# A change to a kernel

A Trainium2 kernel in raw Bass. Each change is traced through the code before it is run; then its result is given, and at the end why.

## The inputs

From the reference program:

~~~python
kernel_name = 'mk_adj_preln_d2_adj_256_02dfce'
_drawn_inputs = setup_inputs
def setup_inputs(seed: int = 0):
    np.random.seed(seed)
    _w = jnp.asarray
    def _rec_inputs():
        import jax
        import jax.numpy as jnp
        _gk = jax.random.key(seed)
        x = -0.000929 + 1 * jax.random.normal(jax.random.fold_in(_gk, 1), (8192, 256), jnp.float32)
        _a = jax.random.bernoulli(jax.random.fold_in(_gk, 2), 0.000488281, (8192, 8192))
        _a = jnp.logical_or(_a, jnp.swapaxes(_a, -1, -2))
        _a = jnp.logical_or(_a, jnp.eye(8192, dtype=bool))
        adj = _a.astype(jnp.int32)
        return x, adj
    x, adj = _rec_inputs()
    def _L0_gnn_setup():
        import jax, jax.numpy as jnp
        import numpy as np
        NEG_INF = -1000000000.0
        LEAKY_SLOPE = 0.2
        key = jax.random.key(seed)
        k1, k2, k3, k4 = jax.random.split(key, 4)
        N, F_IN, F_OUT = (4096, 256, 256)
        h = jax.random.normal(k1, (N, F_IN), dtype=jnp.float32)
        adj = jax.random.randint(k2, (N, N), 0, 2, dtype=jnp.int32)
        W = jax.random.normal(k3, (F_IN, F_OUT), dtype=jnp.float32) / np.sqrt(F_IN)
        a = jax.random.normal(k4, (2 * F_OUT,), dtype=jnp.float32) / np.sqrt(2 * F_OUT)
        return {'h': h, 'adj': adj, 'W': W, 'a': a}
    _L0_gnn_all = _L0_gnn_setup()
    _L0_gnn_in = {k: v for k, v in _L0_gnn_all.items() if k in ('W', 'a', )}
    del _L0_gnn_all
    def _L1_gnn_setup():
        import jax, jax.numpy as jnp
        import numpy as np
        N, D = (8192, 256)
        NEG_BIG = -9000000000000000.0
        key = jax.random.key(seed)
        k1, k2, k3 = jax.random.split(key, 3)
        h = jax.random.normal(k1, (N, D), dtype=jnp.float32)
        adj = jax.random.randint(k2, (N, N), 0, 2, dtype=jnp.int32)
        bound = np.sqrt(6.0 / (2 * D + 1)).astype(np.float32)
        a = jax.random.uniform(k3, (2 * D, 1), dtype=jnp.float32, minval=-bound, maxval=bound)
        return {'h': h, 'adj': adj, 'a': a}
    _L1_gnn_all = _L1_gnn_setup()
    _L1_gnn_in = {k: v for k, v in _L1_gnn_all.items() if k in ('a', )}
    del _L1_gnn_all
    return {
        "x": x,
        "adj": adj,
        "L0_gnn_W": _L0_gnn_in["W"],
        "L0_gnn_a": _L0_gnn_in["a"],
        "L1_gnn_a": _L1_gnn_in["a"],
    }
def setup_inputs(seed=0):
    import zlib
    import numpy as np
    out = dict(_drawn_inputs(seed))
    spreads = {}
    factors = {}
    for name, (base, spread) in spreads.items():
        noise = np.random.default_rng([zlib.crc32(name.encode()), seed]).standard_normal(out[name].shape)
        drawn = base * np.exp(spread * noise) if base else spread * noise
        out[name] = jnp.asarray(drawn.astype(out[name].dtype))
    for name, factor in factors.items():
        out[name] = (out[name] * factor).astype(out[name].dtype)
    return out
~~~

## The kernel

This version passes the check below. Parts that the changes do not touch are left out, as marked.

~~~python
import concourse.bass as bass
from concourse import mybir
from contextlib import ExitStack
import math
EDGE = 0.000488281
MOST = 24
ND = 18
def slot_counts(n, tiles, rows):
    p = 2 * EDGE - EDGE * EDGE
    chance = [math.exp(math.lgamma(n) - math.lgamma(k + 1) - math.lgamma(n - k) + k * math.log(p)
                       + (n - 1 - k) * math.log(1 - p)) for k in range(MOST)]
    counts = []
    for m in range(tiles):
        c = 1
        while c < MOST - 1:
            above = max(0.0, 1.0 - math.fsum(chance[:c + 1]))
            r = tiles * rows
            if r * above + 4 * math.sqrt(r * above * (1 - above)) + 1 <= rows * m:
                break
            c += 1
        counts.append(c)
    return counts
def word_place(t, blocks):
    k, q = divmod(t // 2, blocks)
    return q, (k & 1) * 4 + (k & 2) + k // 4, t % 2
def two_layer_graph_attention(nc, x, adj, w0, a0, a1, key_pos, ident, tri, caps, row_ids, self_pos, out):
    f32, f16 = mybir.dt.float32, mybir.dt.float16
    u16, i32 = mybir.dt.uint16, mybir.dt.int32
    f8, f8e5 = mybir.dt.float8e4, mybir.dt.float8e5
    bf16 = mybir.dt.bfloat16
    ALU = mybir.AluOpType
    ACT = mybir.ActivationFunctionType
    AX = mybir.AxisListType
    RMAX = bass.bass_isa.ReduceOp.max
    P = 128
    N, D = x.shape
    T = N // P
    EPS = 1e-5
    SLOPE0 = 0.2
    SLOPE1 = 0.01
    VS = 2048.0
    BITS = 16
    WPB = P // BITS
    HALF = BITS // 2
    PAIR = 0x0101
    ROW = D + 2
    DV = D + 1
    Q = 4
    QC = N // Q
    QB = QC // P
    XC = 8
    EDGES = [0, 2, XC // 2] + list(range(XC, N // P + 1, XC))
    NCH = len(EDGES) - 1
    TAKE = 24
    XB = 4
    LAG = 5
    XL = 1
    UN = 4
    VU = 16
    NPK = 4
    PKL = 3
    NX = 4
    SP0 = ND
    NS = T - SP0
    assert NS % 2 == 0 and UN == NX == NPK
    KW = 16
    NK = N // KW
    HK = NK // 2
    HT = 16
    KT = 2 * HT
    SLOTS = MOST
    DEG, OWN, H1S, H2S, RSTD, NMR, SELF = range(SLOTS, SLOTS + 7)
    REC = SLOTS + 7
    KC = 20
    KC0 = 2
    NOTHING = -1e30
    SORT = NS + 2
    GROUPS = 8
    GW = N // GROUPS // 4
    BQ = N // BITS // P
    ROUNDS = 3
    pk_d = nc.dram_tensor("packed_adj", (T, P, T * WPB), u16).ap()
    x1_d = nc.dram_tensor("x_after_layer0", (T, P, D), f32).ap()
    h_d = nc.dram_tensor("h_of_layer1", (N + 1, ROW), f32).ap()
    h_by = h_d[1:N + 1, :].rearrange("(q p b) c -> q b p c", q=BQ, p=P, b=BITS)
    def place(t):
        return word_place(t, BQ)
    def h_rows(t):
        q, i, h = place(t)
        return h_by[q, i + HALF * h, :, :]
    rec_d = nc.dram_tensor("sorted_records", (NS * P, REC + D), f32).ap()
    h1_d = nc.dram_tensor("h1_row", (T, P), f32).ap()
    x_v = x.rearrange("(m p h) d -> p m h d", p=P, h=2)
    adj_v = adj.rearrange("(m p h) n -> m h p n", p=P, h=2)
    out_v = out.rearrange("(m p h) d -> p m h d", p=P, h=2)
    outer = ExitStack()
    with outer:
        banks = outer.enter_context(nc.psum_tensor("banks", [P, 8, 512], f32))
        bank = [banks[:, i, :] for i in range(8)]
        h1all = outer.enter_context(nc.sbuf_tensor("h1all", [P, T], f32))
        h2all = outer.enter_context(nc.sbuf_tensor("h2all", [P, T], f32))
        rec = outer.enter_context(nc.sbuf_tensor("rec", [P, NS, REC], i32))
        rec_f = rec[:, :, :].bitcast(f32)
        capv = outer.enter_context(nc.sbuf_tensor("capv", [P, NS], f32))
        cnt = outer.enter_context(nc.sbuf_tensor("cnt", [P, NS], f32))
        full = outer.enter_context(nc.sbuf_tensor("full", [P, 4], f32))
        idf = outer.enter_context(nc.sbuf_tensor("idf", [P, P], f32))
        ctx = ExitStack()
        with ctx:
            def sb(name, shape, dt):
                return ctx.enter_context(nc.sbuf_tensor(name, shape, dt))
            def sem(name):
                return ctx.enter_context(nc.semaphore(name))
            SH = 4
            HV = sb("HV", [P, T + SH, ROW], f32)
            H = HV[:, SH:T + SH, :]
            V0 = HV[:, 0:T, :].bitcast(f16).rearrange("p t (s c) -> p t s c", s=2)
            adj_i = sb("adj_i", [P, Q, QC], i32)
            adj_f = sb("adj_f", [P, 2, N], f8)
            adjT = sb("adjT", [P, 2, HALF, BQ * P], u16)
            adjT_h = adjT[:, :, :, :].bitcast(f8).rearrange("p b i (q r h) -> p b i q r h", q=BQ, h=2)
            pk = sb("pk", [P, NPK, BQ * P], u16)
            idb = sb("idb", [P, P], bf16)
            w_sb = sb("w_sb", [P, 2, DV], f32)
            first = sb("first", [P, D], f32)
            arow = first[:, 0:D]
            a1row = sb("a1row", [P, 2, D], f32)
            HVf = HV[:, :, :].rearrange("p t c -> p (t c)")
            scores = HV[:, SH - 1:SH - 1 + T, DV]
            st = sb("st", [P, XC, 6], f32)
            mv = sb("mv", [P, T, 2], f32)
            std = sb("std", [P, T], f32)
            rstd = sb("rstd", [P, T], f32)
            nmr = sb("nmr", [P, T], f32)
            rmax = sb("rmax", [P, 1], f32)
            Mb = sb("Mb", [P, 1], f32)
            nM = sb("nM", [P, 1], f32)
            p0 = sb("p0", [P, T], f32)
            p0s = sb("p0s", [P, T], f32)
            junk = sb("junk", [P, D], f32)
            eps = sb("eps", [P, 1], f32)
            xt = sb("xt", [P, NX, D], f32)
            x1 = sb("x1", [P, NX, D], f32)
            hh = sb("hh", [P, NX, ROW], f32)
            rden = sb("rden", [P, 2], f32)
            hT = sb("hT", [P, 2, 2, P], f32)
            ysb = sb("ysb", [P, D], f32)
            lr = sb("lr", [P, D], f32)
            st1 = sb("st1", [P, 6], f32)
            keypos = sb("keypos", [P, NK], f32)
            fold4 = sb("fold4", [P, 2, 4 * GW], i32)
            fold2 = sb("fold2", [P, 2 * GW], i32)
            fold1 = sb("fold1", [P, 2, 2, GW], i32)
            tail = HV[:, T:T + SH, :].rearrange("p a b -> p (a b)")
            kraw = tail[:, 0:NK]
            khi = tail[:, NK:NK + UN * KT].rearrange("p (u s) -> p u s", u=UN)
            ki = tail[:, NK + UN * KT:NK + 2 * UN * KT].rearrange("p (u s) -> p u s", u=UN).bitcast(i32)
            ktop = sb("ktop", [P, UN, KT], f32)
# ... lines 159 to 163 left out
            kbase = ktop
            kc = sb("kc", [P, UN, ROUNDS, KT], f32)
            fl = sb("fl", [P, 4], f32)
            cnt8 = sb("cnt8", [P, UN], f32)
            trib = sb("trib", [P, 2 * P], f16)
            own = sb("own", [P, NS], i32)
            selfpos = sb("selfpos", [P, NS], f32)
            selff = sb("selff", [P, NS], f32)
            low = tail.bitcast(f16)
            over = low[:, 0:(KC + 1) * NS].rearrange("p (k m) -> p k m", k=KC + 1)
            scanb = low[:, (KC + 1) * NS:(2 * KC + 1) * NS].rearrange("p (k m) -> p k m", k=KC)
            scana = w_sb[:, :, :].rearrange("p c n -> p (c n)").bitcast(f16)[:, 0:KC * NS]\
                .rearrange("p (k m) -> p k m", k=KC)
            member = hT[:, :, :, :].rearrange("p b c n -> p (b c n)").bitcast(f16)[:, 0:KC * NS]\
                .rearrange("p (k m) -> p k m", k=KC)
            prod = tail[:, 0:KC * NS].rearrange("p (k m) -> p k m", k=KC)
            xr = sb("xr", [P, SH, REC + D], f32)
            sums2 = sb("sums2", [P, 2, KC], f16)
            pbs = sb("pbs", [P, KC], f32)
            rsum = sb("rsum", [P, NS], f32)
            rank = sb("rank", [P, NS], i32)
            fence = sb("fence", [P, 2], f32)
            mv1 = sb("mv1", [P, 2], f32)
            h12 = sb("h12", [P, 2], f32)
            std1 = sb("std1", [P, 1], f32)
            rstd1 = sb("rstd1", [P, T], f32)
            nmr1 = sb("nmr1", [P, T], f32)
            h1T = fold4[0:T, 0, 0:P].bitcast(f32)
            turned = [banks[:, i, 0:BQ * P // 2] for i in range(2)]
            acc = [bank[2], bank[3]]
            tps = [bank[4], bank[5]]
            wps = [bank[3], bank[6], bank[7]]
            kps = [bank[6], bank[7]]
            const_in = sem("const_in")
            w_in = sem("w_in")
            warm = sem("warm")
            x_in = [sem(f"x_in{i}") for i in range(XB)]
            adj_in = [sem(f"adj_in{i}") for i in range(Q)]
            xt_in = [sem(f"xt_in{i}") for i in range(NX)]
            ones_set = sem("ones_set")
            ucol_ready = sem("ucol_ready")
            st_ready = sem("st_ready")
            mv_ready = sem("mv_ready")
            std_ready = sem("std_ready")
            rstd_ready = sem("rstd_ready")
            nmr_ready = sem("nmr_ready")
            h_ready = sem("h_ready")
            hT_ready = sem("hT_ready")
            proj_ready = sem("proj_ready")
            wh_ready = sem("wh_ready")
            rmax_ready = sem("rmax_ready")
            M_ready = sem("M_ready")
            nM_ready = sem("nM_ready")
            p0_ready = sem("p0_ready")
            p0s_ready = sem("p0s_ready")
            vhi_ready = sem("vhi_ready")
            v0_ready = sem("v0_ready")
            conv_done = sem("conv_done")
            quarters_seen = sem("quarters_seen")
            masks_due = sem("masks_due")
            idb_ready = sem("idb_ready")
            words_ps = sem("words_ps")
            pk_ready = sem("pk_ready")
            pk_out = [sem(f"pk_out{i}") for i in range(NPK)]
            adjT_ready = sem("adjT_ready")
            acc_ready = sem("acc_ready")
            rden_ready = sem("rden_ready")
            tr_ready = sem("tr_ready")
            ysb_ready = sem("ysb_ready")
            lr_ready = sem("lr_ready")
            x1_ready = sem("x1_ready")
            st1_ready = sem("st1_ready")
            mv1_ready = sem("mv1_ready")
            std1_ready = sem("std1_ready")
            rstd1_ready = sem("rstd1_ready")
            nmr1_ready = sem("nmr1_ready")
            hh_ready = sem("hh_ready")
            h12_ready = sem("h12_ready")
            h12_kept = sem("h12_kept")
            adj_read = sem("adj_read")
            fold_ready = sem("fold_ready")
            keys_ready = sem("keys_ready")
            top_ready = sem("top_ready")
            dec_ready = sem("dec_ready")
            c24_ready = sem("c24_ready")
            dummy_set = sem("dummy_set")
            dummy_out = sem("dummy_out")
            hh_ones = sem("hh_ones")
            sort_ready = sem("sort_ready")
            totals_ready = sem("totals_ready")
            rank_ps = sem("rank_ps")
            rank_ready = sem("rank_ready")
            rec_copied = sem("rec_copied")
            rec_in = sem("rec_in")
            h1T_ps = sem("h1T_ps")
            h1T_sb = sem("h1T_sb")
            h1_out = sem("h1_out")
            x1_out = [sem(f"x1_out{i}") for i in range(NX)]
            xs_in = [sem(f"xs_in{i}") for i in range(SH)]
            xs_out = [sem(f"xs_out{i}") for i in range(SH)]
            hh_out = [sem(f"hh_out{i}") for i in range(NX)]
            block = ctx.enter_context(nc.Block())
            SPARSE, DENSE = SP0, -NS
            CONVERTS = list(range(T - 2 * Q * 4 - 4, T - 4, 4))
            FOLDS = {CONVERTS[Q - 1] + 3: 0, CONVERTS[2 * Q - 1] + 3: 1}
            def offset(t):
                return SPARSE if t < NS else DENSE
            @block.sync
            def _(sp):
                def load_chunk(c):
                    if c >= XB:
                        sp.wait_ge(x_in[c % XB], c // XB * 32)
                    for h in range(2):
                        sp.dma_start(H[:, EDGES[c] + h:EDGES[c + 1]:2, 0:D],
                                     x_v[:, EDGES[c] // 2:EDGES[c + 1] // 2, h, :]).then_inc(x_in[c % XB], 16)
                load_chunk(0)
                sp.dma_start(w_sb[:, :, 1:DV], w0.rearrange("(c p) n -> p c n", p=P)).then_inc(w_in, 16)
                sp.dma_start(arow, a0[D:2 * D].rearrange("(o n) -> o n", o=1)
                             .partition_broadcast(P)).then_inc(w_in, 16)
                sp.dma_start(idf[:, :], ident).then_inc(w_in, 16)
                for c in range(1, NCH):
                    load_chunk(c)
                sp.dma_start(a1row[:, :, :], a1.rearrange("(o s n) b -> o s (n b)", o=1, s=2)
                             .partition_broadcast(P)).then_inc(const_in, 16)
                sp.dma_start(keypos[:, :], key_pos.rearrange("(o n) -> o n", o=1).partition_broadcast(P))\
                    .then_inc(const_in, 16)
                sp.dma_start(trib[:, :], tri).then_inc(const_in, 16)
                sp.dma_start(capv[:, :], caps.rearrange("(o n) -> o n", o=1).partition_broadcast(P))\
                    .then_inc(const_in, 16)
                sp.dma_start(own[:, :], row_ids).then_inc(const_in, 16)
                sp.dma_start(selfpos[:, :], self_pos).then_inc(const_in, 16)
                sp.wait_ge(dummy_set, 2)
                sp.dma_start(h_d[0:1, :], hh[0:1, 0, :]).then_inc(dummy_out, 16)
                sp.wait_ge(hh_ones, 1)
                def load(t, off, quarters, first):
                    for q in quarters:
                        if not first:
                            sp.wait_ge(conv_done, t * Q - Q + q + 1)
                        sp.dma_start(adj_i[:, q, :], adj_v[(t + off) // 2, (t + off) % 2, :, q * QC:(q + 1) * QC])\
                            .then_inc(adj_in[q], 16)
                def load_x(t, off, b, first):
                    if not first:
                        sp.wait_ge(x1_ready, t - NX + 1)
                    sp.dma_start(xt[:, b, :], x_v[:, (t + off) // 2, (t + off) % 2, :]).then_inc(xt_in[b], 16)
                def store_words(t, off, pb):
                    sp.wait_ge(pk_ready, t + 1)
                    sp.dma_start(pk_d[t + off, :, :], pk[:, pb, :]).then_inc(pk_out[pb], 16)
                def store_x1(t, off, b):
                    sp.wait_ge(x1_ready, t + 1)
                    sp.dma_start(x1_d[bass.ds(t + off, 1), :, :].rearrange("o p n -> p (o n)"),
                                 x1[:, b, :]).then_inc(x1_out[b], 16)
                def store_h(t, off, b):
                    sp.wait_ge(h12_kept, 3 * t + 3)
                    sp.dma_start(h_rows(t + off), hh[:, b, :]).then_inc(hh_out[b], 16)
                def whole(t):
                    if t < T:
                        load(t, offset(t), range(0, 1), t == 0)
                    if PKL <= t < T + PKL:
                        store_words(t - PKL, offset(t - PKL), (t - PKL) % NPK)
                    if t < T:
                        load(t, offset(t), range(1, 2), t == 0)
                    if LAG <= t:
                        store_x1(t - LAG, offset(t - LAG), (t - LAG) % NX)
                    if XL <= t < T + XL:
                        load_x(t - XL, offset(t - XL), (t - XL) % NX, t - XL < NX)
                    if LAG + 1 <= t:
                        store_h(t - LAG - 1, offset(t - LAG - 1), (t - LAG - 1) % NX)
                    if t < T:
                        load(t, offset(t), range(2, Q), t == 0)
                for t in range(T + XL):
                    whole(t)
                for i in range(SH):
                    sp.wait_ge(xs_out[i], 16 * len(range(i, NS, SH)))
                sp.dma_start(rec_f[:, :, :], rec_d[:, 0:REC].rearrange("(m p) c -> p m c", p=P)).then_inc(rec_in, 16)
                for t in range(T + XL, T + LAG):
                    whole(t)
                sp.wait_ge(h1T_sb, 1)
                sp.dma_start(h1_d, h1T).then_inc(h1_out, 16)
                store_h(T - 1, DENSE, NX - 1)
                sp.wait_ge(rec_in, 16)
                sp.wait_ge(h1_out, 16)
                for b in range(NPK):
                    sp.wait_ge(pk_out[b], 16 * (T // NPK))
                for b in range(NX):
                    sp.wait_ge(x1_out[b], 16 * (T // NX))
                    sp.wait_ge(hh_out[b], 16 * (T // NX))
            @block.gpsimd
            def _(pool):
                nc.gpsimd.memset(eps[:, :], EPS).then_inc(ones_set, 1)
                nc.gpsimd.memset(hh[0:1, 0, 0:DV], 0.0).then_inc(dummy_set, 1)
                nc.gpsimd.memset(hh[0:1, 0, DV:ROW], NOTHING).then_inc(dummy_set, 1)
                nc.gpsimd.memset(HV[:, SH:T + SH, D:ROW], 1.0).then_inc(ones_set, 1)
                pool.wait_ge(dummy_out, 16)
                nc.gpsimd.memset(hh[:, :, D:DV], 1.0).then_inc(hh_ones, 1)
                pool.wait_ge(rmax_ready, 1)
                nc.gpsimd.partition_all_reduce(Mb[:, :], rmax[:, :], P, RMAX).then_inc(M_ready, 1)
                pool.wait_ge(rank_ready, 1)
                def copy_record(m):
                    nc.gpsimd.tensor_copy(xr[:, m % SH, 0:REC], rec_f[:, m, :]).then_inc(rec_copied, 1)
                def order(m):
                    pool.wait_ge(xs_in[m % SH], 16 * (m // SH + 1))
                    pool.wait_ge(rec_copied, m + 1)
                    pool.indirect_dma_start(rec_d, bass.IndirectOffsetOnAxis(ap=rank[:, m:m + 1], axis=0),
                                            xr[:, m % SH, :], None).then_inc(xs_out[m % SH], 16)
                for m in range(NS):
                    if m >= SH:
                        pool.wait_ge(xs_out[m % SH], 16 * (m // SH))
                    pool.wait_ge(x1_out[m % NX], 16 * (m // NX + 1))
                    pool.dma_start(xr[:, m % SH, REC:REC + D], x1_d[SP0 + m, :, :]).then_inc(xs_in[m % SH], 16)
                    copy_record(m)
                    if m >= 2:
                        order(m - 2)
                order(NS - 2)
                order(NS - 1)
                for i in range(SH):
                    pool.wait_ge(xs_out[i], 16 * len(range(i, NS, SH)))
            @block.scalar
            def _(act):
                def convert(t, b, qs, first):
                    for q in qs:
                        act.wait_ge(adj_in[q], (t + 1) * 16)
                        if not first and q == qs[0]:
                            act.wait_ge(adj_read, t - 1)
                        act.sem_inc(quarters_seen, 1)
                        nc.scalar.activation(adj_f[:, b, q * QC:(q + 1) * QC], adj_i[:, q, :],
                                             ACT.Copy, scale=2.0, saturate=False).then_inc(conv_done, 1)
                def roots(c):
                    act.wait_ge(mv_ready, EDGES[c + 1])
                    nc.scalar.activation(std[:, EDGES[c]:EDGES[c + 1]], mv[:, EDGES[c]:EDGES[c + 1], 1],
                                         ACT.Sqrt, bias=eps[:, :]).then_inc(std_ready, 1)
                def copy_hT(t):
                    act.wait_ge(tr_ready, t + 1)
                    if t >= 2:
                        act.wait_ge(proj_ready, t - 1)
                    nc.scalar.activation(hT[:, t % 2, :, :].rearrange("p c n -> p (c n)"),
                                         tps[t % 2][:, 0:D], ACT.Copy).then_inc(hT_ready, 1)
                def relus(c):
                    act.wait_ge(nmr_ready, c + 1)
                    for t in range(EDGES[c], EDGES[c + 1]):
                        nc.scalar.activation(H[:, t, 0:D], H[:, t, 0:D], ACT.Relu,
                                             scale=rstd[:, t:t + 1],
                                             bias=nmr[:, t:t + 1]).then_inc(h_ready, 1)
                        if t >= 2:
                            copy_hT(t - 2)
                        if t in CONVERTS:
                            k = CONVERTS.index(t)
                            convert(k // Q, k // Q, [k % Q], True)
                act.wait_ge(ones_set, 1)
                nc.scalar.activation(std1[:, :], eps[:, :], ACT.Sqrt, bias=eps[:, :]).then_inc(warm, 1)
                roots(0)
                relus(0)
                roots(1)
                for c in range(2, NCH):
                    roots(c)
                    if c == NCH - 1:
                        act.wait_ge(warm, 1)
                        nc.scalar.activation(std1[:, :], eps[:, :], ACT.Exp).then_inc(warm, 1)
                    relus(c - 1)
                relus(NCH - 1)
                copy_hT(T - 2)
                copy_hT(T - 1)
                def copy_words(t, b, pb, reuse):
                    act.wait_ge(words_ps, t + 1)
                    if reuse is not None:
                        act.wait_ge(pk_out[pb], reuse)
                    nc.scalar.activation(pk[:, pb, :], turned[b].bitcast(u16), ACT.Copy).then_inc(pk_ready, 1)
                for t in range(2):
                    copy_words(t, t, t, None)
                act.wait_ge(wh_ready, T)
                act.wait_ge(nM_ready, 1)
                nc.scalar.activation(p0[:, :], scores, ACT.Exp, bias=nM[:, :]).then_inc(p0_ready, 1)
                act.wait_ge(p0s_ready, 1)
                def weigh(t, first):
                    if not first:
                        act.wait_ge(v0_ready, t - SH + 1)
                    nc.scalar.activation(V0[:, t, 0, 0:DV], H[:, t, 0:DV], ACT.Copy,
                                         scale=p0s[:, bass.ds(t, 1)]).then_inc(vhi_ready, 1)
                for t in range(SH):
                    weigh(t, True)
                for t in range(SH, VU):
                    weigh(t, False)
                with act.Fori(1, T // VU) as k:
                    for j in range(VU):
                        weigh(k * VU + j, False)
                def roots1(t):
                    act.wait_ge(mv1_ready, t + 1)
                    nc.scalar.activation(std1[:, :], mv1[:, 1:2], ACT.Sqrt, bias=eps[:, :])\
                        .then_inc(std1_ready, 1)
                def finish(t, b):
                    act.wait_ge(nmr1_ready, t + 1)
                    nc.scalar.activation(hh[:, b, 0:D], x1[:, b, :], ACT.Relu,
                                         scale=rstd1[:, bass.ds(t, 1)],
                                         bias=nmr1[:, bass.ds(t, 1)]).then_inc(hh_ready, 1)
                def copy_sums(t, b):
                    act.wait_ge(rden_ready, t + 1)
                    if t is not 0:
                        act.wait_ge(lr_ready, t)
                    nc.scalar.activation(ysb[:, :], acc[b][:, 0:D], ACT.Copy, scale=rden[:, b:b + 1])\
                        .then_inc(ysb_ready, 1)
                def step(t, j, reuse, pk_reuse, converts=True, words=True):
                    if converts:
                        convert(t + 3, (j + 1) % 2, range(0, 1), False)
                    if words:
                        copy_words(t + 1, (j + 1) % 2, (j + 1) % NPK, pk_reuse)
                    copy_sums(t - 1, (j - 1) % 2)
                    if converts:
                        convert(t + 3, (j + 1) % 2, range(1, Q // 2), False)
                    roots1(t - 1)
                    if converts:
                        convert(t + 3, (j + 1) % 2, range(Q // 2, Q - 1), False)
                    if reuse is not None:
                        act.wait_ge(hh_out[(j - 1) % NX], reuse)
                    finish(t - 1, (j - 1) % NX)
                    if converts:
                        convert(t + 3, (j + 1) % 2, range(Q - 1, Q), False)
                convert(2, 0, range(0, Q), False)
                convert(3, 1, range(0, Q // 2), False)
                copy_words(2, 0, 2, None)
                convert(3, 1, range(Q // 2, Q), False)
                act.wait_ge(hh_ones, 1)
                for t in range(1, 2 * NX):
                    step(t, t % NX, 16 if t > NX else None, 16 * ((t + 1) // NPK) or None, words=t > 1)
                with act.Fori(2, T // NX - 1) as k:
                    for j in range(NX):
                        step(k * NX + j, j, k * 16 - 16 if j == 0 else k * 16, k * 16 + 16 * ((j + 1) // NPK))
                last = T // NX - 1
                for j in range(NX):
                    t = last * NX + j
                    step(t, j, 16 * (last - 1) if j == 0 else 16 * last, 16 * ((t + 1) // NPK),
                         t + 3 < T, t + 1 < T)
                copy_sums(T - 1, 1)
                roots1(T - 1)
                act.wait_ge(hh_out[NX - 1], 16 * last)
                finish(T - 1, NX - 1)
            @block.vector
            def _(dve):
                def score_columns():
                    dve.wait_ge(w_in, 16 * 3)
                    nc.vector.tensor_copy(idb[:, :], idf[:, :]).then_inc(idb_ready, 1)
                    for c in range(2):
                        nc.vector.tensor_tensor_reduce(out=junk[:, :], in0=w_sb[:, c, 1:DV], in1=arow,
                                                       scale=1.0, scalar=0.0, op0=ALU.mult, op1=ALU.add,
                                                       accum_out=w_sb[:, c, 0:1]).then_inc(ucol_ready, 1)
                        dve.wait_ge(ucol_ready, c + 1)
                def take_wh(t):
                    dve.wait_ge(proj_ready, t + 1)
                    at = (SH + t) * ROW
                    nc.vector.tensor_copy(HVf[:, at - 1:at + D], wps[t % 3][:, 0:DV]).then_inc(wh_ready, 1)
                def statistics(c):
                    dve.wait_ge(x_in[c % XB], 32 * (c // XB + 1))
                    if c:
                        dve.wait_ge(mv_ready, EDGES[c])
                    for t in range(EDGES[c], EDGES[c + 1]):
                        nc.vector.bn_stats(st[:, t % XC, :], H[:, t, 0:D]).then_inc(st_ready, 1)
                        if t >= TAKE:
                            take_wh(t - TAKE)
                    for t in range(EDGES[c], EDGES[c + 1]):
                        dve.wait_ge(st_ready, t + 1)
                        nc.vector.bn_aggr(mv[:, t, :], st[:, t % XC, :]).then_inc(mv_ready, 1)
                def scales(c):
                    cs = slice(EDGES[c], EDGES[c + 1])
                    dve.wait_ge(std_ready, c + 1)
                    nc.vector.reciprocal(rstd[:, cs], std[:, cs]).then_inc(rstd_ready, 1)
                    dve.wait_ge(mv_ready, EDGES[c + 1])
                    dve.wait_ge(rstd_ready, c + 1)
                    nc.vector.scalar_tensor_tensor(nmr[:, cs], mv[:, cs, 0], -1.0, rstd[:, cs],
                                                   ALU.mult, ALU.mult).then_inc(nmr_ready, 1)
                statistics(0)
                scales(0)
                score_columns()
                statistics(1)
                scales(1)
                dve.wait_ge(ones_set, 2)
                for c in range(2, NCH):
                    statistics(c)
                    if c > 2:
                        scales(c - 1)
                def fold(t, b, part):
                    whole = adj_f[:, b, :].bitcast(i32)
                    four, one = fold4[:, b, :], fold1[:, b, :, :]
                    if part == 0:
                        dve.wait_ge(conv_done, t * Q + Q)
                        nc.vector.scalar_tensor_tensor(four, whole[:, 0:4 * GW], 1, whole[:, 4 * GW:8 * GW],
                                                       ALU.logical_shift_right, ALU.bitwise_or)\
                            .then_inc(adj_read, 1)
                    elif part == 1:
                        dve.wait_ge(adj_read, t + 1)
                        nc.vector.scalar_tensor_tensor(fold2[:, :], four[:, 0:2 * GW], 2, four[:, 2 * GW:4 * GW],
                                                       ALU.logical_shift_right, ALU.bitwise_or)\
                            .then_inc(fold_ready, 1)
                    elif part == 2:
                        dve.wait_ge(fold_ready, t * 3 + 1)
                        nc.vector.tensor_scalar(one[:, 0, :], fold2[:, 0:GW], 3, None, ALU.logical_shift_right)\
                            .then_inc(fold_ready, 1)
                    else:
                        dve.wait_ge(fold_ready, t * 3 + 2)
                        nc.vector.scalar_tensor_tensor(one[:, 1, :], fold2[:, GW:2 * GW], 1, one[:, 0, :],
                                                       ALU.logical_shift_left, ALU.bitwise_or)\
                            .then_inc(fold_ready, 1)
                def make_keys(t, b):
                    dve.wait_ge(fold_ready, t * 3 + 3)
                    nc.vector.tensor_tensor(kraw, fold1[:, b, 1, :].bitcast(u16), keypos[:, :], ALU.add)\
                        .then_inc(keys_ready, 1)
                def unpack(t, b, pb):
                    dve.wait_ge(pk_ready, t + 1)
                    for i in range(HALF):
                        if i <= 6:
                            last = nc.vector.tensor_scalar(adjT[:, b, i, :], pk[:, pb, :], PAIR << i, 6 - i,
                                                           ALU.bitwise_and, ALU.logical_shift_left)
                        else:
                            last = nc.vector.tensor_scalar(adjT[:, b, i, :], pk[:, pb, :], PAIR << i, i - 6,
                                                           ALU.bitwise_and, ALU.logical_shift_right)
                    last.then_inc(adjT_ready, 1)
                for t in range(T - TAKE, T - TAKE + XC - 2):
                    take_wh(t)
                    if t in FOLDS:
                        for part in range(4):
                            fold(FOLDS[t], FOLDS[t], part)
                scales(NCH - 1)
                for t in range(T - TAKE + XC - 2, T):
                    take_wh(t)
                    if t in FOLDS:
                        for part in range(4):
                            fold(FOLDS[t], FOLDS[t], part)
                dve.wait_ge(wh_ready, T)
                nc.vector.reduce_max(rmax[:, :], scores, AX.X).then_inc(rmax_ready, 1)
                nc.vector.memset(full[:, :], 0.0)
                nc.vector.memset(fl[:, :], 0.0)
                unpack(0, 0, 0)
                unpack(1, 1, 1)
                dve.wait_ge(M_ready, 1)
                nc.vector.tensor_scalar(nM[:, :], Mb[:, :], -1.0, None, ALU.mult).then_inc(nM_ready, 1)
                dve.wait_ge(p0_ready, 1)
                nc.vector.tensor_scalar(p0s[:, :], p0[:, :], VS, None, ALU.mult).then_inc(p0s_ready, 1)
                with dve.Fori(0, T // VU) as k:
                    for j in range(VU):
                        t = k * VU + j
                        dve.wait_ge(vhi_ready, t + 1)
                        nc.vector.scalar_tensor_tensor(V0[:, t, 1, 0:DV], H[:, t, 0:DV],
                                                       p0s[:, bass.ds(t, 1)], V0[:, t, 0, 0:DV],
                                                       ALU.mult, ALU.subtract).then_inc(v0_ready, 1)
                def normalise(t, b):
                    dve.wait_ge(acc_ready, t + 1)
                    nc.vector.reciprocal(rden[:, b:b + 1], acc[b][:, D:DV]).then_inc(rden_ready, 1)
                def keep_dots(t, off, b):
                    nc.vector.tensor_copy(h1all[:, bass.ds(t + off, 1)], h12[:, 0:1]).then_inc(h12_kept, 1)
                    nc.vector.tensor_copy(h2all[:, bass.ds(t + off, 1)], h12[:, 1:2]).then_inc(h12_kept, 1)
                    nc.vector.tensor_copy(hh[:, b, DV:ROW], h12[:, 1:2]).then_inc(h12_kept, 1)
                def add_x(t, b, n_in, reuse, kept, off):
                    dve.wait_ge(ysb_ready, t + 1)
                    nc.vector.scalar_tensor_tensor(lr[:, :], ysb[:, :], SLOPE0, ysb[:, :], ALU.mult,
                                                   ALU.max).then_inc(lr_ready, 1)
                    dve.wait_ge(lr_ready, t + 1)
                    dve.wait_ge(xt_in[b], n_in)
                    if reuse is not None:
                        dve.wait_ge(x1_out[b], reuse)
                    nc.vector.tensor_tensor(x1[:, b, :], lr[:, :], xt[:, b, :], ALU.add)\
                        .then_inc(x1_ready, 1)
                    dve.wait_ge(x1_ready, t + 1)
                    nc.vector.bn_stats(st1[:, :], x1[:, b, :]).then_inc(st1_ready, 1)
                    dve.wait_ge(st1_ready, t + 1)
                    if kept is not None:
                        keep_dots(t - 1, off, (b - 1) % NX)
                    nc.vector.bn_aggr(mv1[:, :], st1[:, :]).then_inc(mv1_ready, 1)
                def scale_h(t):
                    dve.wait_ge(std1_ready, t + 1)
                    nc.vector.reciprocal(rstd1[:, t:t + 1], std1[:, :]).then_inc(rstd1_ready, 1)
                    dve.wait_ge(mv1_ready, t + 1)
                    dve.wait_ge(rstd1_ready, t + 1)
                    nc.vector.scalar_tensor_tensor(nmr1[:, t:t + 1], mv1[:, 0:1], -1.0, rstd1[:, t:t + 1],
                                                   ALU.mult, ALU.mult).then_inc(nmr1_ready, 1)
                def dots(t, b, kept):
                    dve.wait_ge(hh_ready, t + 1)
                    if kept is not None:
                        dve.wait_ge(h12_kept, kept)
                    for s in range(2):
                        nc.vector.tensor_tensor_reduce(out=junk[:, :], in0=hh[:, b, 0:D],
                                                       in1=a1row[:, s, :], scale=1.0, scalar=0.0,
                                                       op0=ALU.mult, op1=ALU.add,
                                                       accum_out=h12[:, s:s + 1])\
                            .then_inc(h12_ready, 1)
                        dve.wait_ge(h12_ready, 2 * t + s + 1)
# ... lines 646 to 665 left out
                BITS_OPS = 13 + 5 * ROUNDS
                PER = BITS_OPS + 1
                def lists(e):
                    return min(UN, NS - e * UN)
                def decode_bits(e):
                    n = [0]
                    def done(instruction):
                        n[0] += 1
                        instruction.then_inc(dec_ready, 1)
                        dve.wait_ge(dec_ready, e * PER + n[0])
# ... lines 676 to 719 left out
                def decode_end(e):
                    u = lists(e)
                    dve.wait_ge(c24_ready, (e * UN + u) * 5)
                    nc.vector.tensor_copy(rec[:, e * UN:e * UN + u, 0:SLOTS], c24[:, 0:u, :])
                    nc.vector.tensor_copy(cnt[:, e * UN:e * UN + u], cnt8[:, 0:u])
                    nc.vector.tensor_tensor(full[:, :], full[:, :], fl[:, :], ALU.max)\
                        .then_inc(dec_ready, 1)
                    dve.wait_ge(dec_ready, e * PER + PER)
                def decode(e, j):
                    if j == 0:
                        decode_bits(e)
                    decode_list(e, j)
                    if j == lists(e) - 1:
                        decode_end(e)
# ... lines 734 to 754 left out
                def counts(t):
                    return (16 * ((t - 1) // NX + 1), 16 * ((t - 1) // NX) or None, 3 * (t - 1) or None,
                            offset(t - 2))
                SCAN = [1 << i for i in range((NS - 1).bit_length())]
# ... lines 759 to 774 left out
                def sort_scan():
                    src = member
                    for i, d in enumerate(SCAN):
                        dst = (scanb, scana)[i % 2]
                        nc.vector.tensor_copy(dst[:, :, 0:d], src[:, :, 0:d]).then_inc(sort_ready, 1)
                        nc.vector.tensor_tensor(dst[:, :, d:NS], src[:, :, d:NS], src[:, :, 0:NS - d], ALU.add)\
                            .then_inc(sort_ready, 1)
                        dve.wait_ge(sort_ready, KC + 4 + 2 * (i + 1))
                        src = dst
# ... lines 784 to 833 left out
                def transpose_h(t):
                    pe.wait_ge(h_ready, t + 1)
                    if t >= 2:
                        pe.wait_ge(hT_ready, t - 1)
                    for c in range(2):
                        last = nc.tensor.transpose(tps[t % 2][:, c * P:(c + 1) * P],
                                                   H[:, t, c * P:(c + 1) * P], idf[:, :])
                    last.then_inc(tr_ready, 1)
# ... lines 842 to 907 left out
        G = 3
        NGD = SP0 // G
        AGAIN = T - -(-(T - SP0) // (2 * G)) * (2 * G)
        SHIFT = AGAIN - NGD * G
        NG = NGD + (T - AGAIN) // G
        assert AGAIN >= 0 and NGD % 2 == 0 and SHIFT % 2 == 0
        GC = G * P
        CB = 4
        NC = T // CB
        C = NGD * NC
        HS = 8
        UB = 2
        NU = NC // UB
        HB = CB // 2
        AN = 4
        RB = 2 * AN
        BIG = 2.0 ** 100
        BS = 6
        NBUF = 4
        LEAD = 3
        FIRST = 1.25
        HEAD = 0.25
        OUT_LAG = 5
        NOUT = 6
        NACC = 3
# ... lines 933 to 946 left out
        def lead_of(q):
            return sum(1 for b in begin if b < q + LEAD) if q < len(row) else len(batch)
        def ended(q):
            if q == len(row):
                return NS
            return sum(1 for m in range(NS - 1) if q > at[m + 1] + min(3, slots[m + 1] - 1))
        ctx = ExitStack()
        with ctx:
            def sb(name, shape, dt):
                return ctx.enter_context(nc.sbuf_tensor(name, shape, dt))
            def sem(name):
                return ctx.enter_context(nc.semaphore(name))
# ... lines 959 to 1046 left out
                def load_words(g, half, shift=0):
                    at = half * (T // 2 * WPB)
                    sp.dma_start(pkg[:, half, :, :],
                                 pk_d[bass.ds(g * G + shift, G), :, at:at + T // 2 * WPB]
                                 .rearrange("g p n -> p g n")).then_inc(pkg_in[half], 16)
                def load_h1(g, b, shift=0):
                    sp.dma_start(h1bc[:, b, :], h1_d[bass.ds(g * G + shift, G), :]
                                 .rearrange("g p -> (g p)").rearrange("(o n) -> o n", o=1)
                                 .partition_broadcast(P)).then_inc(h1bc_in[b], 16)
# ... lines 1056 to 1063 left out
                def load_rows(m):
                    if m >= NOUT:
                        sp.wait_ge(so_out[m % NOUT], m // NOUT * 16)
                    sp.dma_start(sout[:, m % NOUT, :], rec_d[m * P:(m + 1) * P, REC:REC + D]).then_inc(x1s_in[m % NOUT], 16)
                def load_x1(g, shift=0):
                    sp.dma_start(x1g[:, :, :], x1_d[bass.ds(g * G + shift, G), :, :]
                                 .rearrange("g p n -> p g n")).then_inc(x1g_in, 16)
                def store_out(k, b, shift=0):
                    sp.wait_ge(o_ready, k * (2 * G) + (b * G + G))
                    for i in range(G):
                        sp.dma_start(out_v[:, bass.ds(k * G + (b + shift // 2 + (b + i) // 2), 1), (b + i) % 2, :]
                                     .rearrange("p o d -> p (o d)"), x1g[:, i, :]).then_inc(o_out, 16)
                def stored(k, b):
                    sp.wait_ge(o_out, k * (32 * G) + 16 * G * (b + 1))
                def next_words(g, half, shift=0):
                    sp.wait_ge(bits_ready, g * NU + (half + 1) * (NU // 2))
                    load_words(g + 1, half, shift)
                def next_h1(g, b, shift=0):
                    sp.wait_ge(sign_ready, (g * NC + NC) * 2)
                    load_h1(g + 2, b, shift)
# ... lines 1084 to 1146 left out
                def scatter(m):
                    pool.wait_ge(so_ready, m + 1)
                    pool.indirect_dma_start(
                        out, bass.IndirectOffsetOnAxis(ap=rec[:, m, OWN:OWN + 1], axis=0),
                        sout[:, m % NOUT, :], None).then_inc(so_out[m % NOUT], 16)
# ... lines 1152 to 1175 left out
                def high_halves(t, j, n_in):
                    act.wait_ge(h_in[j // 2], n_in)
                    for s, V in ((0, Vp), (1, Vn)):
                        nc.scalar.activation(V[:, t, 0, :], hs[:, j, :], ACT.Copy,
                                             scale=Es[:, s, tiles[t]:tiles[t] + 1]).then_inc(vhi1_ready, 1)
                def signs(u, n, g2, c, h, reuse):
                    if reuse:
                        act.wait_ge(unit_used, u - RB + 1)
                        act.sem_inc(halves_seen, 1)
                    for jb in range(h * HB, (h + 1) * HB):
                        j = c * CB + jb
                        i = nc.scalar.activation(adjn_b[:, c % AN, jb // 2, :, jb % 2], h1bc[:, g2, :], ACT.Relu,
                                                 scale=-BIG, bias=nh2[:, tiles[j]:tiles[j] + 1], saturate=False)
                    i.then_inc(sign_ready, 1)
                def scale_sums(g, first):
                    act.wait_ge(fac_ready, g * 2 + 2)
                    if not first:
                        act.wait_ge(o_ready, g * G)
                    for i in range(G):
                        nc.scalar.activation(evn[:, i, :], bank[2 * i + 1][:, 0:D], ACT.Copy,
                                             scale=fac[:, 1, i:i + 1]).then_inc(evn_ready, 1)
                def weights(k):
                    m, s0, s1 = batch[k]
                    act.wait_ge(gat_in[k % NBUF], 16 * fills[k])
                    if k >= 2:
                        act.wait_ge(w8_ready, k - 1)
                    for i, scale in ((0, 1.0), (1, SLOPE1)):
                        nc.scalar.activation(e8[:, k % 2, i, 0:s1 - s0], gat[:, k % NBUF, 0:s1 - s0, DV],
                                             ACT.Exp, scale=scale, bias=hb[:, i, m:m + 1]).then_inc(e8_ready, 1)
                def self_row(m):
                    if m >= NACC:
                        act.wait_ge(so_ready, m - NACC + 1)
                    act.wait_ge(x1s_in[m % NOUT], 16 * (m // NOUT + 1))
                    nc.scalar.activation(sacc[:, m % NACC, 0, 0:D], sout[:, m % NOUT, :], ACT.Relu,
                                         scale=wself[:, 1, m:m + 1], bias=wself[:, 2, m:m + 1])\
                        .then_inc(self_added, 1)
                    nc.scalar.activation(sacc[:, m % NACC, 0, D:DV], wself[:, 0, m:m + 1], ACT.Copy)\
                        .then_inc(self_added, 1)
                def weigh(k0, k1):
                    for k in range(k0, k1):
                        if batch[k][1] == 0:
                            self_row(batch[k][0])
                        weights(k)
                def halves(c):
                    for j in range(CB):
                        t = c * CB + j
                        high_halves(t, t % HS, t // HS * 32 + 32)
                def signs_of(n):
                    if n % NC == 0:
                        act.wait_ge(h1bc_in[n // NC % 2], 16 * (n // NC // 2 + 1))
                    for h in range(2):
                        signs(2 * n + h, n, n // NC % 2, n % NC, h, 2 * n + h >= RB)
# ... lines 1228 to 1253 left out
                    def dense(g, g2, n_in, tail):
                        act.wait_ge(h1bc_in[g2], n_in)
                        for c in range(NC):
                            for h in range(2):
                                signs((g * NC + c) * 2 + h, g * NC + c, g2, c, h, True)
                            if c == 0 and tail:
                                scale_sums(g - 1, False)
# ... lines 1261 to 1317 left out
                def low_halves(t, j):
                    for s, V in ((0, Vp), (1, Vn)):
                        dve.wait_ge(vhi1_ready, 2 * t + s + 1)
                        nc.vector.scalar_tensor_tensor(V[:, t, 1, :], hs[:, j, :],
                                                       Es[:, s, tiles[t]:tiles[t] + 1], V[:, t, 0, :],
                                                       ALU.mult, ALU.subtract).then_inc(v_ready, 1)
# ... lines 1324 to 1340 left out
                def masks(c):
                    at = c % UB * (CB // 2)
                    return (adjp[:, c // UB % 2, at:at + CB // 2, :].rearrange("p i r -> p (i r)").bitcast(i32),
                            adjn[:, c % AN, :, :].rearrange("p i r -> p (i r)").bitcast(i32))
                def negatives(n, g, c):
                    both, part = masks(c)
                    if c % UB == 0:
                        dve.wait_ge(bits_ready, g * NU + c // UB + 1)
                    dve.wait_ge(sign_ready, n * 2 + 2)
                    nc.vector.scalar_tensor_tensor(part, both, 0, part, ALU.logical_shift_right, ALU.bitwise_and)\
                        .then_inc(neg_ready, 1)
                def positives(n, c):
                    both, part = masks(c)
                    dve.wait_ge(neg_ready, n + 1)
                    nc.vector.scalar_tensor_tensor(both, both, 0, part, ALU.logical_shift_right, ALU.bitwise_xor)\
                        .then_inc(pos_ready, 1)
# ... lines 1357 to 1376 left out
                def add_negatives(g):
                    for i in range(G):
                        dve.wait_ge(evn_ready, g * G + i + 1)
                        dve.wait_ge(pos_taken, g * G + i + 1)
                        nc.vector.scalar_tensor_tensor(x1g[:, i, :], x1g[:, i, :], 1.0, evn[:, i, :],
                                                       ALU.mult, ALU.add)\
                            .then_inc(o_ready, 1)
                def larger(k):
                    b = batch[k][2] - batch[k][1]
                    dve.wait_ge(e8_ready, 2 * k + 2)
                    if k >= 2:
                        dve.wait_ge(row_added, begin[k - 1])
                    nc.vector.tensor_tensor(w8[:, k % 2, 0:b], e8[:, k % 2, 0, 0:b], e8[:, k % 2, 1, 0:b],
                                            ALU.max).then_inc(w8_ready, 1)
# ... lines 1391 to 1409 left out
                def join(m):
                    dve.wait_ge(row_added, at[m + 1])
                    sums = sacc[:, m % NACC, 0, :]
                    nc.vector.scalar_tensor_tensor(sums, sums, 1.0, sacc[:, m % NACC, 1, :], ALU.mult, ALU.add)\
                        .then_inc(sacc_ready, 1)
                def divide(m):
                    dve.wait_ge(sacc_ready, m + 1)
                    nc.vector.reciprocal(srd[:, m % 2:m % 2 + 1], sacc[:, m % NACC, 0, D:DV])\
                        .then_inc(srd_ready, 1)
                def add_x1(m):
                    dve.wait_ge(srd_ready, m + 1)
                    dve.wait_ge(x1s_in[m % NOUT], 16 * (m // NOUT + 1))
                    nc.vector.scalar_tensor_tensor(sout[:, m % NOUT, :], sacc[:, m % NACC, 0, 0:D],
                                                   srd[:, m % 2:m % 2 + 1], sout[:, m % NOUT, :],
                                                   ALU.mult, ALU.add).then_inc(so_ready, 1)
# ... lines 1425 to 1533 left out
_INS = ['x', 'adj', 'L0_gnn_W', 'L0_gnn_a', 'L1_gnn_a']
def kernel(**inputs):
# ... lines 1536 to 1541 left out
    def add(name, a):
        arrays[name] = a
        args.append(nc.dram_tensor(name, a.shape, _mybir.dt.from_np(a.dtype), kind="ExternalInput").ap())
# ... lines 1545 to 1556 left out
    out = nc.dram_tensor("out", inputs["x"].shape, _mybir.dt.float32, kind="ExternalOutput").ap()
# ... lines 1558 to 1561 left out
~~~

## The check

Each version is built for the chip and then run in the instruction-level simulator with its race detector on. The run must end, and the outputs must be finite and agree with the reference within bounds. A version can fail by a data race, a semaphore race, a deadlock, NaN or inf, wrong values, a read of memory that it has not written, or a refusal by the build. The simulator fills memory that was never written with NaN and refuses most reads of bytes that still belong to an earlier tile.

## Change 1, to the kernel above

~~~diff
--- before.py
+++ after.py
@@ -51,6 +51,7 @@
     XC = 8
     EDGES = [0, 2, XC // 2] + list(range(XC, N // P + 1, XC))
     NCH = len(EDGES) - 1
+    DIRECT = 3
     TAKE = 24
     XB = 4
     LAG = 5
@@ -410,15 +411,16 @@
                             convert(k // Q, k // Q, [k % Q], True)
                 act.wait_ge(ones_set, 1)
                 nc.scalar.activation(std1[:, :], eps[:, :], ACT.Sqrt, bias=eps[:, :]).then_inc(warm, 1)
-                roots(0)
-                relus(0)
-                roots(1)
-                for c in range(2, NCH):
+                for c in range(DIRECT):
+                    roots(c)
+                    relus(c)
+                for c in range(DIRECT, NCH):
                     roots(c)
                     if c == NCH - 1:
                         act.wait_ge(warm, 1)
                         nc.scalar.activation(std1[:, :], eps[:, :], ACT.Exp).then_inc(warm, 1)
-                    relus(c - 1)
+                    if c > DIRECT:
+                        relus(c - 1)
                 relus(NCH - 1)
                 copy_hT(T - 2)
                 copy_hT(T - 1)
@@ -531,12 +533,13 @@
                 statistics(0)
                 scales(0)
                 score_columns()
-                statistics(1)
-                scales(1)
+                for c in range(1, DIRECT):
+                    statistics(c)
+                    scales(c)
                 dve.wait_ge(ones_set, 2)
-                for c in range(2, NCH):
+                for c in range(DIRECT, NCH):
                     statistics(c)
-                    if c > 2:
+                    if c > DIRECT:
                         scales(c - 1)
                 def fold(t, b, part):
                     whole = adj_f[:, b, :].bitcast(i32)
~~~

### Trace

1. The hunks in order.
 - Hunk 1 adds the constant `DIRECT = 3`.
 - Hunk 2 (scalar queue) runs `roots(c)` then `relus(c)` for c = 0, 1, 2. It then loops c from 3 with `roots(c)`, and with `relus(c - 1)` only for `c > DIRECT`. It touches std, mv, H, hT, `std_ready`, `h_ready`, `hT_ready`, and the waits on `mv_ready`, `nmr_ready`, `tr_ready`, `proj_ready`.
 - Hunk 3 (vector queue) runs `statistics(c)`, `scales(c)` for c = 1, 2 before `dve.wait_ge(ones_set, 2)`, then loops from 3 with `scales(c - 1)` for c > 3. It touches st, mv, rstd, nmr and their semaphores, and `take_wh` inside `statistics`.

2. Sizes. N = 8192 and P = 128, so T = 64. `EDGES = [0, 2, XC // 2] + list(range(XC, N // P + 1, XC))` gives 0, 2, 4, 8, 16, 24, 32, 40, 48, 56, 64, and NCH = 10. Chunk 2 is tiles 4 to 7, chunk 3 is 8 to 15, chunk 4 is 16 to 23, and chunk 5 is 24 to 31.

3. Is each chunk still handled exactly once?
 - Scalar queue before: r0 l0 r1 r2 l1 r3 l2 r4 l3 ... r9 l8 l9 (r = roots, l = relus).
 - Scalar queue after: r0 l0 r1 l1 r2 l2 r3 r4 l3 r5 l4 ... r9 l8 l9.
 - Vector queue before: s0 c0 s1 c1 s2 s3 c2 s4 c3 s5 c4 ... s9 c8, later c9 (s = statistics, c = scales).
 - Vector queue after: s0 c0 s1 c1 s2 c2 s3 s4 c3 s5 c4 ... s9 c8, later c9.
 All ten indices appear once in each. The cumulative counts in `act.wait_ge(nmr_ready, c + 1)` and `dve.wait_ge(std_ready, c + 1)` keep their meaning.

4. Does chunk 2 move ahead of something that `dve.wait_ge(ones_set, 2)` guarded? The second `ones_set` increment comes from `memset(HV[:, SH:T + SH, D:ROW], 1.0)`, which writes columns D and D+1 of H. `statistics(2)` reads `H[:, t, 0:D]`, and `relus` writes `H[:, t, 0:D]`, so the columns are disjoint. The access that spills into those columns is `take_wh`, writing `HVf[:, at - 1:at + D]`. It runs only for `t >= TAKE`, that is t ≥ 24 in chunk 5, still after the wait. No conflict arises here.

5. Does the short cycle inside one chunk close? For c = 2, `roots(2)` needs `mv_ready` 8, which `statistics(2)` supplies. `scales(2)` needs `std_ready` 3, from `roots(2)`. `relus(2)` needs `nmr_ready` 3, from `scales(2)`. That handshake ends by itself. It leaves open what else sits inside `relus(2)`.

6. `relus` also contains `copy_hT(t - 2)`. That function waits `tr_ready, t + 1` and, for t ≥ 2, `act.wait_ge(proj_ready, t - 1)`. By hand for chunk 2:
 - t = 4: `copy_hT(2)` needs `proj_ready` 1.
 - t = 5: `copy_hT(3)` needs 2.
 - t = 6: `copy_hT(4)` needs 3.
 - t = 7: `copy_hT(5)` needs 4, so projection 3 must have finished.

7. Can projection 3 finish at that moment? The body of `project` is left out. The printed lines fix where its results lie: `wps = [bank[3], bank[6], bank[7]]`, and `take_wh(t)` waits `proj_ready, t + 1` and reads `wps[t % 3][:, 0:DV]`. Projection 3 therefore lands in `wps[0]`, the bank holding projection 0 until `take_wh(0)` copies it out. The code before the change passed, and its tensor queue must have kept projection 3 behind `take_wh(0)`. Nothing on the scalar queue ahead of `copy_hT(3)`, which feeds projection 3, depends on `take_wh(0)`. The order must therefore come from a semaphore incremented by the vector queue at or after `take_wh(0)`, whatever its name; `wh_ready` is the one that take increments. The Trainium skill's PSUM page says an unguarded matmul write beside a VectorE read of one bank and quadrant is a collision, so the order could not be missing.

8. Where is `take_wh(0)` on the vector queue? It is in `statistics` under `if t >= TAKE: take_wh(t - TAKE)`, with t = 24, the first tile of `statistics(5)`. The later `take_wh` loops start at T - TAKE = 40. So `proj_ready` cannot reach 4 until the vector queue enters `statistics(5)`.

9. The old order at this point, as a test of the reasoning. The scalar queue ran r3 before l2, so when it stopped in l2 at t = 7, `std_ready` already stood at 4. The vector queue went s3, c2, s4, c3 (needs `std_ready` 4, present), s5, reached t = 24 and took projection 0. That freed projection 3, and `copy_hT(5)` went on. The old placement supplied exactly what was needed.

10. The new order at this point.
 - Scalar: r0 l0 r1 l1 r2, then l2. At t = 7 it stops at `act.wait_ge(proj_ready, 4)`. `std_ready` stands at 3. `roots(3)` comes next on the same queue, behind the stopped wait.
 - Vector: s0 c0, score columns, s1 c1 s2 c2, `ones_set`, s3 (no scales, since `3 > 3` is false), s4, reaching `mv_ready` 24. Then `scales(3)`: `dve.wait_ge(std_ready, 4)`. It stops, as the value is 3.
 - Tensor: projections 0, 1 and 2 are done and `proj_ready` is 3. Projection 3 is held until `take_wh(0)`, which sits behind the stopped `scales(3)`.

11. Is there another way out? `std_ready` is incremented only in `roots`, once per chunk, on the scalar queue. `proj_ready` is the tensor queue's and needs projection 3. The chunk loads on sync use `x_in` alone, and none of the loads on sync or the gpsimd memsets increments either semaphore. The waits are in each queue's program order, and queues do not pass a wait. The cycle is scalar `copy_hT(5)` → projection 3 → `take_wh(0)` → vector `scales(3)` → scalar `roots(3)` → scalar `copy_hT(5)`.

12. Remaining places. The `warm` wait and the Exp preload stay at c = 9 after `roots(9)`. The `CONVERTS` tiles begin at 64 - 32 - 4 = 28, inside `relus(5)`, whose position is unchanged. `st` is indexed modulo 8, and its reuse keeps the `mv_ready` wait. No new operand or buffer is introduced.

13. Weighing. The columns and counts are sound, but the move of `relus(2)` ahead of `roots(3)` closes a cycle through the three projection banks and the `take_wh` placed at tile 24. It depends on no timing: every schedule reaches `std_ready` 3 and `proj_ready` 3. The unseen `project` body is constrained by the bank reuse, so the forecast is a hang in the first phase.

Verdict before the run: it deadlocks (chance of passing: 4 in 100).

### Result

The version deadlocked.

~~~text
DeadlockException: Deadlock detected!
simulate(): machine quiescent with 15 timeline(s) still parked — deadlock:
  Core 0: ACT waits for PE, PE waits for DVE, DVE waits for ACT.
  The program has branches, so an instruction said to be still to come may never run.
  Core 0: ACT is stuck at I-1587 (EventSemaphore, just before kernel.py:399): tr_ready (Sem146) is 5 and must be >= 6. PE I-8558 (Matmult, kernel.py:842) would add 1, but comes 4 instructions after I-8553, where PE is stuck; 58 more instructions would add to it.
  Core 0: PE is stuck at I-8553 (Matmult, kernel.py:852): wh_ready (Sem125) is 0 and must be >= 1. DVE I-2827 (TensorCopy, kernel.py:513) would add 1, but comes 5 instructions after I-2819, where DVE is stuck; 63 more instructions would add to it.
  Core 0: DVE is stuck at I-2819 (Reciprocal, kernel.py:528): std_ready (Sem119) is 3 and must be >= 4. ACT I-1590 (Activation, kernel.py:393) would add 1, but comes 2 instructions after I-1587, where ACT is stuck; 6 more instructions would add to it.
  Core 0: SP is stuck at I-95 (DMACopy, kernel.py:303): conv_done (Sem133) is 0 and must be >= 1. ACT I-1686 (Activation, kernel.py:389) would add 1, but comes 70 instructions after I-15
~~~

## Trying a fix

Steps 10 and 11 found this cycle; `wh_ready` 0 and `std_ready` 3 fit. Only ACT's wait differs: `copy_hT(5)` stops at `tr_ready` 5, short of 6, one line before `proj_ready`. `roots(3)` must precede that copy, while all relus of chunk 2 keep their early place.

~~~diff
--- before.py
+++ after.py
@@ -405,4 +405,6 @@
                                              scale=rstd[:, t:t + 1],
                                              bias=nmr[:, t:t + 1]).then_inc(h_ready, 1)
+                        if t == EDGES[DIRECT] - 1:
+                            roots(DIRECT)
                         if t >= 2:
                             copy_hT(t - 2)
@@ -416,5 +418,6 @@
                     relus(c)
                 for c in range(DIRECT, NCH):
-                    roots(c)
+                    if c > DIRECT:
+                        roots(c)
                     if c == NCH - 1:
                         act.wait_ge(warm, 1)
~~~

After the relu of tile 7, `roots(3)` needs only `mv_ready` 16, which `statistics(3)` supplies after `scales(2)`. `std_ready` 4 then releases `scales(3)`, `take_wh(0)` and the held projection, and `copy_hT(5)` proceeds. Each root still runs once, in order, and from `roots(4)` on the queues match the passing order. The remaining risk is a race in the left-out tensor code from the earlier relus; the existing waits make that unlikely. Chance of passing: 93 in 100.

The patched version passed the check.

The run confirms that the cycle is gone and the check passes; the patched version was not run on a chip. The patch cures the fault and keeps every early relu, giving up only that `copy_hT(5)` comes ahead of `roots(3)`. The cause's "must precede" is too strong: DVE could also take projection 0 before `scales(3)`. Its "one line before" is two: `if t >= 2:` stands between.

## Why change 1 failed

The rule comes from the code: each queue runs in order, so a wait blocks what follows, its own queue's later increments included. Before the change, ACT ran `roots(3)` before `relus(2)`, and that protected the wait in `scales(3)`.

A chip would hang too, on unsatisfiable semaphore waits, a cause that the Trainium skill's page on debugging hangs names (not run).

The trace in hindsight. The trace's forecast was right. Step 10, with step 11, decided it by tracing all three queues. One detail there is false: step 10 has ACT stop "at `act.wait_ge(proj_ready, 4)`", while the message shows the `tr_ready` wait that comes first in `copy_hT(5)`. Transpose 5 is queued behind the matmul where PE is stuck, so step 11's cycle passes through it. Step 7 rested on the left-out `project` and inferred a hold on the bank; the result settles that as a wait for `wh_ready` 1.

To carry over. When a change moves work ahead of another call on an in-order queue, list every wait inside the moved work and follow each to its supplier through the other queues, including bank-reuse waits whose release is tied to a fixed offset such as `TAKE`.
